# A change to a kernel

A Trainium2 kernel in raw Bass. Each change is traced through the code before it is run; then its result is given, and at the end why.

## The inputs

From the reference program:

~~~python
kernel_name = 'mk_decoder_preln_d1_seqx_r4_e7ee21'
~~~

The reference program's inputs, by name, type and shape:

~~~text
x: float32 [4, 1024, 256]
ctx_1024: float32 [4, 77, 256]
mask_BxSxS2_ik0: int32 [4, 1024, 77]
L0_attn_qkv_w: float32 [768, 256]
L0_attn_qkv_b: float32 [768]
L0_attn_out_w: float32 [256, 256]
L0_attn_out_b: float32 [256]
L0_xattn_Wq: float32 [256, 256]
L0_xattn_bq: float32 [256]
L0_xattn_Wk: float32 [256, 256]
L0_xattn_bk: float32 [256]
L0_xattn_Wv: float32 [256, 256]
L0_xattn_bv: float32 [256]
L0_xattn_Wo: float32 [256, 256]
L0_xattn_bo: float32 [256]
L0_ffn_index_b: int32 [512]
L0_ffn_index_t: int32 [512]
L0_ffn_sw1: float32 [128, 256]
L0_ffn_sb1: float32 [128]
L0_ffn_sw2: float32 [128, 256]
L0_ffn_sb2: float32 [128]
L0_ffn_sw3: float32 [256, 128]
L0_ffn_sb3: float32 [256]
L0_ffn_s_ln_g: float32 [128]
L0_ffn_s_ln_b: float32 [128]
L0_ffn_sg_w: float32 [1, 256]
L0_ffn_sg_b: float32 [1]
L0_ffn_eg_w: float32 [8, 256]
L0_ffn_eg_b: float32 [8]
L0_ffn_exp_bias: float32 [8]
L0_ffn_ew1: float32 [8, 128, 256]
L0_ffn_eb1: float32 [8, 128]
L0_ffn_ew2: float32 [8, 128, 256]
L0_ffn_eb2: float32 [8, 128]
L0_ffn_ew3: float32 [8, 256, 128]
L0_ffn_eb3: float32 [8, 256]
L0_ffn_sel_ln_g: float32 [128]
L0_ffn_sel_ln_b: float32 [128]
~~~

## The kernel

This version passes the check below. Parts that the changes do not touch are left out, as marked.

~~~python
from collections import namedtuple
from contextlib import ExitStack
import concourse.bass as bass
from concourse import mybir
F32 = mybir.dt.float32
BF16 = mybir.dt.bfloat16
I32 = mybir.dt.int32
U32 = mybir.dt.uint32
ALU = mybir.AluOpType
ACT = mybir.ActivationFunctionType
P = 128
NB, S, D = 4, 1024, 256
TPB = S // P
NT = NB * TPB
CH = D // P
NH, HD = 16, 16
HC = NH // CH
HV = HD + 1
RG = 4
KX = 77
HF = 128
NE = 8
MT = 512 // P
EPS = 1e-6
LN_EPS = 1e-5
FAR = 3e38
LOW = 1e30
XSCALE = 1.0 / 16.0
GT = 4
NG = NT // GT
GW = GT * P
AHEAD = 8
BLOCKS = (2, 3, 0, 1)
NS = NT + 5
def wait(eng, sem, value):
    if value > 0:
        eng.wait_ge(sem, value)
def decoder_block(nc, A):
    ctx = ExitStack()
    with ctx:
        def sb(name, shape, dt=F32):
            return ctx.enter_context(nc.sbuf_tensor(name, shape, dt))
        def sem(name):
            return ctx.enter_context(nc.semaphore(name))
# ... lines 45 to 56 left out
        b_v = sb("b_v", [P, D])
        w_out = sb("w_out", [P, CH, D])
        b_out = sb("b_out", [P, D])
        b_xqkv = sb("b_xqkv", [P, 3, CH])
# ... lines 61 to 113 left out
        s_t = sb("s_t", [P, RG, 4, P])
        attn_t = sb("attn_t", [P, 2, CH, P])
        h2 = sb("h2", [P, 2, D])
        h2t = sb("h2t", [P, 2, CH, P])
# ... lines 118 to 124 left out
        def kt(slot, ch):
            return arena[:, slot, ch * GW:(ch + 1) * GW]
        def qall(slot, ch):
            return arena[:, slot, (CH + ch) * GW:(CH + ch + 1) * GW]
        def qpar(slot, ch, par):
            k = 2 * CH + 2 * ch + par
            return arena[:, slot, k * GW:(k + 1) * GW]
        def ksum(slot, ch):
            return arena[:, 2, (CH * slot + ch) * GW:(CH * slot + ch + 1) * GW]
        def qkc(slot, ch):
            k = 2 * CH + CH * slot + ch
            return arena[:, 2, k * GW:(k + 1) * GW]
# ... lines 137 to 190 left out
        sbank = [ctx.enter_context(nc.psum_tensor(f"sbank{i}", [P, 512], F32)) for i in range(RG)]
        bank = [ctx.enter_context(nc.psum_tensor(f"bank{i}", [P, 512], F32)) for i in range(4)]
        ident_in, consts_in = sem("ident_in"), sem("consts_in")
        w_qkv_in, b_qkv_in, w_attn_in, w_x_in, w_ffn_in, w_moe_in = (
            sem(f"{n}_in") for n in ("w_qkv", "b_qkv", "w_attn", "w_x", "w_ffn", "w_moe"))
        x_in = [sem(f"x_in{g}") for g in range(NG)]
        mask_in = [sem(f"mask_in{g}") for g in range(2)]
        rows_stored = [sem(f"rows_stored{g}") for g in range(NG)]
        out_stored = sem("out_stored")
        (t1_done, qk_done, v_done, s_done, ktr_done, st_done, t2_done, sc_done, num_done, den_done, ptr_done,
         rdt_done, out_done, px_done, prep_pe, t3_done, x1_done, x12_done, ztr_done, y_done) = (
            sem(f"pe_{n}") for n in ("t1", "qk", "v", "s", "ktr", "st", "t2", "xscore", "num", "den", "ptr",
                                     "rdt", "out", "px", "prep", "t3", "x1", "x12", "ztr", "y"))
        (s_copied, h1_ready, h1t_ready, ktok_ready, qpar_ready, h2t_ready, exp_done, pt_ready, rdx_ready,
         rdt_ready, prep_act, h3_ready, h3t_ready, hx_ready, th_ready) = (
            sem(f"act_{n}") for n in ("s", "h1", "h1t", "ktok", "qpar", "h2t", "exp", "pt", "rdx", "rdt",
                                      "prep", "h3", "h3t", "hx", "th"))
        (x1_ready, x2_ready, stat_done, mv_ready, s_masked, qk_ready, qkc_ready, ksum_ready, state_ready,
         v_ready, max_done, nmx_ready, attn_ready, den_ready, rden_ready, rsum_done, xmask_ready, prep_dve,
         init_dve, first_stat, mv_first_ready, u_ready, z_ready, zstat_done, zmv_ready, out_ready) = (
            sem(f"dve_{n}") for n in ("x1", "x2", "stat", "mv", "s_masked", "qk", "qkc", "ksum", "state",
# ... lines 212 to 235 left out
        def tok(t):
            return slice((t % GT) * P, (t % GT + 1) * P)
        def starts(t):
            return t % TPB == 0
        def is_tile(t):
            return 0 <= t < NT
        def updates(t):
            return t - t // TPB
        @block.sync
        def _(sp):
            def load(dst, src, done):
                sp.dma_start(dst, src).then_inc(done, 16)
            def wide(name, n=P):
                return A[name].partition_broadcast(n)
            def chunks(name):
                return A[name].rearrange("(c p) n -> p c n", p=P)
# ... lines 252 to 267 left out
            load(ln_b[:, :], A["ln_b"], w_ffn_in)
            for g in range(3, NG):
                load(x[:, g * GT:(g + 1) * GT, :], x_v[g], x_in[g])
            sp.wait_ge(x1_ready, 1)
            load(we_12[:, :, :, :], A["we_12"].rearrange("e (c p) n -> p e c n", p=P), w_moe_in)
            load(we_3[:, :, :], A["we_3"].rearrange("e p n -> p e n"), w_moe_in)
# ... lines 274 to 280 left out
            for t in range(NT):
                sp.wait_ge(x2_ready, t + 1)
                sp.dma_start(rows_v[t], x[:, t, :]).then_inc(rows_stored[t // GT], 16)
            for g in range(NG):
                sp.wait_ge(out_ready, GT * (g + 1))
                sp.dma_start(out_v[g], x[:, g * GT:(g + 1) * GT, :]).then_inc(out_stored, 16)
            sp.wait_ge(out_stored, 16 * NG)
            sp.wait_ge(scattered, 16 * MT)
        @block.tensor
        def _(pe):
            def transpose(dst, src):
                return pe.transpose(dst, src, ident[:, :])
            def tr_h1(t, dst):
                wait(pe, h1_ready, t + 1)
                for ch in range(CH):
                    mm = transpose(dst[:, ch * P:(ch + 1) * P], h1[:, t % 2, ch * P:(ch + 1) * P])
                mm.then_inc(t1_done, 1)
            def qk_block(g, blk, dst):
                wait(pe, h1t_ready, GT * (g + 1))
                cb = BLOCKS[blk]
                for ch in range(CH):
                    mm = pe.matmul(dst[:, :], w_qkv[:, ch, cb * P:(cb + 1) * P], h1t[:, g % 3, ch, :],
                                   start=(ch == 0), stop=(ch == CH - 1))
                mm.then_inc(qk_done, 1)
            def values(t):
                wait(pe, h1t_ready, t + 1)
                for ch in range(CH):
                    mm = pe.matmul(bank[0][:, 0:D], h1t[:, (t // GT) % 3, ch, tok(t)], w_qkv[:, ch, 2 * D:3 * D],
                                   start=(ch == 0), stop=(ch == CH - 1))
                mm.then_inc(v_done, 1)
            def scores(t):
                slot = (t // GT) % 2
                wait(pe, qk_ready, 4 * (t // GT) + 2)
                wait(pe, qpar_ready, 4 * (t // GT + 1))
                wait(pe, s_masked, 2 * t)
                wait(pe, s_copied, 2 * t)
                for ch in range(CH):
                    for par in range(2):
                        for r in range(RG):
                            rows = slice(32 * r, 32 * r + 32)
                            col = (2 * ch + par) * P
                            mm = pe.matmul(sbank[r][:, col:col + P], kt(slot, ch)[rows, tok(t)],
                                           qpar(slot, ch, par)[rows, tok(t)], start=True, stop=True)
                mm.then_inc(s_done, 1)
            def from_state(t):
                slot = (t // GT) % 2
                wait(pe, h1t_ready, min(t + 1 + AHEAD + 1, NT))
                wait(pe, x2_ready, t - 2)
                wait(pe, state_ready, 2 * updates(t - 1) + 2)
                for ch in range(CH):
                    for r in range(RG):
                        rows = slice(32 * r, 32 * r + 32)
                        pe.matmul(bank[3][rows, ch * P:(ch + 1) * P],
                                  state[rows, (t - 1) % 3, ch, :, :].rearrange("p s e -> p (s e)"),
                                  qall(slot, ch)[rows, tok(t)], start=(ch == 0), stop=False, skip_group_check=True)
            def numerators(t):
                wait(pe, h1t_ready, min(t + 1 + AHEAD + 1, NT))
                wait(pe, x2_ready, t - 2)
                first = starts(t)
                wait(pe, s_masked, 2 * t + 2)
                wait(pe, s_pooled, 2 * t + 2)
                wait(pe, v_ready, t + 1)
                for ch in range(CH):
                    for par in range(2):
                        for r in range(RG):
                            head = HC * ch + 2 * r + par
                            v_of = vp[:, t % 3, head // 2, 32 * par:32 * par + 32]
                            mm = pe.matmul(bank[3][32 * r:32 * r + 32, ch * P:(ch + 1) * P], v_of,
                                           s_t[:, r, 2 * ch + par, :], start=(first and ch + par == 0),
                                           stop=(ch + par == 2), skip_group_check=True)
                mm.then_inc(num_done, 1)
            def step(pe, i):
                K, M, B, F, V = i, i - 1, i - 3, i + AHEAD, i + 1
                g = i // GT + 1
                if is_tile(M):
                    scores(M)
                if is_tile(B):
                    wait(pe, h2_ready, B + 1)
                    wait(pe, pt_ready, B)
                    for ch in range(CH):
                        mm = transpose(bank[1][:, ch * P:(ch + 1) * P], h2[:, B % 2, ch * P:(ch + 1) * P])
                    mm.then_inc(t2_done, 1)
                if is_tile(F):
                    wait(pe, x2_ready, i - 3)
                    tr_h1(F, bank[3])
                if g < NG:
                    wait(pe, x1_ready, i - 1)
                    qk_block(g, i % GT, bank[0])
                if is_tile(K):
                    wait(pe, qk_ready, 4 * (K // GT) + 2)
                    if is_tile(B):
                        wait(pe, h2t_ready, B + 1)
                    for ch in range(CH):
                        mm = transpose(bank[1][:, ch * P:(ch + 1) * P], kt((K // GT) % 2, ch)[:, tok(K)])
                    mm.then_inc(ktr_done, 1)
                if is_tile(K):
                    wait(pe, qkc_ready, 2 * (K // GT) + 2)
                    wait(pe, rdt_ready, K)
                    for ch in range(CH):
                        mm = pe.matmul(bank[2][:, ch * HC:(ch + 1) * HC], qkc((K // GT) % 2, ch)[:, tok(K)], head8[:, :],
                                       start=(ch == 0), stop=(ch == CH - 1), skip_group_check=True)
                    mm.then_inc(den_done, 1)
                if is_tile(M) and not starts(M):
                    from_state(M)
                if is_tile(V):
                    wait(pe, qk_ready, min(4 * NG, 4 * g + i % GT + 1))
                    wait(pe, x1_ready, i - 1)
                    values(V)
                if is_tile(K) and (K + 1) % TPB:
                    wait(pe, ktok_ready, K + 1)
                    wait(pe, den_ready, K + 1)
                    wait(pe, v_ready, K + 1)
                    for ch in range(CH):
                        for r in range(RG):
                            col = D + ch * 2 * HD
                            v_of = vp[:, K % 3, RG * ch + r, :].rearrange("p (s e) -> p s e", s=2)[:, :, 0:HD]
                            mm = pe.matmul(bank[2][32 * r:32 * r + 32, col:col + 2 * HD],
                                           k_tok[:, K % 2, ch * P + 32 * r:ch * P + 32 * r + 32], v_of,
                                           start=True, stop=True, skip_group_check=True)
                    mm.then_inc(st_done, 1)
                if is_tile(B):
                    if is_tile(K):
                        wait(pe, ktok_ready, K + 1)
                    wait(pe, h2t_ready, B + 1)
                    off = (B // TPB) * KX
                    for ch in range(CH):
                        mm = pe.matmul(bank[1][:, 0:KX], h2t[:, B % 2, ch, :], w_score[:, ch, off:off + KX],
                                       start=(ch == 0), stop=(ch == CH - 1))
                    mm.then_inc(sc_done, 1)
                if is_tile(M):
                    numerators(M)
                if is_tile(B):
                    wait(pe, exp_done, B + 1)
                    transpose(bank[1][0:KX, 0:P], prob[:, B % 2, :]).then_inc(ptr_done, 1)
                if is_tile(M):
                    wait(pe, attn_ready, M + 1)
                    if is_tile(V):
                        wait(pe, v_ready, V + 1)
                    for ch in range(CH):
                        mm = pe.matmul(bank[0][:, 0:D], attn_t[:, M % 2, ch, :], w_out[:, ch, :],
                                       start=(ch == 0), stop=(ch == CH - 1))
                    mm.then_inc(out_done, 1)
                if is_tile(K):
                    wait(pe, rdx_ready, K + 1)
                    wait(pe, state_ready, 2 * (updates(K) + ((K + 1) % TPB != 0)))
                    for ch in range(CH):
                        mm = transpose(bank[2][:, ch * P:(ch + 1) * P], rdx[:, ch * P:(ch + 1) * P])
                    mm.then_inc(rdt_done, 1)
                if is_tile(B):
                    wait(pe, pt_ready, B + 1)
                    if is_tile(M):
                        wait(pe, attn_ready, M + 1)
                    pe.matmul(bank[3][:, 0:D], prob_t[:, B % 2, :], w_value[0:KX, B // TPB, :], start=True, stop=True)\
                        .then_inc(px_done, 1)
            def prep(pe):
                pe.wait_ge(w_x_in, 16 * 7)
                pe.wait_ge(qk_ready, 4)
                for n, (w, out) in enumerate(((w_xk, 0), (w_xv, 2))):
                    for fo in range(CH):
                        for ec in range(CH):
                            mm = pe.matmul(sbank[out + fo][:, 0:NB * KX], w[:, ec, fo * P:(fo + 1) * P],
                                           ctx_t[:, ec, :], start=(ec == 0), stop=(ec == CH - 1))
                        mm.then_inc(prep_pe, 1)
                for eo in range(CH):
                    pe.wait_ge(prep_act, 2)
                    for fc in range(CH):
                        mm = pe.matmul(sbank[eo][:, 0:NB * KX], w_xq[:, fc, eo * P:(eo + 1) * P],
                                       xk_t[:, fc, :], start=(fc == 0), stop=(fc == CH - 1))
                    mm.then_inc(prep_pe, 1)
                pe.wait_ge(prep_act, 4)
                pe.wait_ge(prep_dve, 1)
                for fc in range(CH):
                    mm = pe.matmul(sbank[2][:, 0:NB * KX], bq_wide[:, fc, :], xk_t[:, fc, :],
                                   start=(fc == 0), stop=(fc == CH - 1))
                mm.then_inc(prep_pe, 1)
                for pr in range(2):
                    if pr:
                        pe.wait_ge(prep_act, 5)
                    for i in range(2):
                        bt = 2 * pr + i
                        for fc in range(CH):
                            mm = pe.matmul(sbank[3 - 3 * pr][0:KX, i * D:(i + 1) * D], xv_t[:, fc, bt * KX:(bt + 1) * KX],
                                           w_xo[:, fc, :], start=(fc == 0), stop=(fc == CH - 1))
                    mm.then_inc(prep_pe, 1)
                pe.wait_ge(prep_act, 6)
                pe.wait_ge(prep_dve, 3)
                pe.matmul(sbank[1][:, 0:D], lnb_wide[:, :], w_3[:, :], start=True, stop=False, skip_group_check=True)
                pe.matmul(sbank[1][:, D:2 * D], mean128[:, :], w_3c[:, :], start=False, stop=True,
                          skip_group_check=True).then_inc(prep_pe, 1)
            def ffn(pe, n):
                if n + 1 < NG:
                    G = n + 1
                    wait(pe, h3_ready, GT * (G + 1))
                    wait(pe, h3t_ready, 2 * G)
                    for ch in range(CH):
                        for j in range(GT):
                            mm = transpose(sbank[ch][:, j * P:(j + 1) * P], h3[:, j, ch * P:(ch + 1) * P])
                    mm.then_inc(t3_done, 1)
                if 0 <= n < NG:
                    wait(pe, h3t_ready, 2 * (n + 1))
                    wait(pe, th_ready, n)
                    wait(pe, z_ready, n)
                    for blk in range(2):
                        for ch in range(CH):
                            mm = pe.matmul(sbank[2 + blk][:, :], w_12[:, ch, blk * HF:(blk + 1) * HF], h3t[:, n % 2, ch, :],
                                           start=(ch == 0), stop=(ch == CH - 1))
                        mm.then_inc((x1_done, x12_done)[blk], 1)
                if 0 <= n - 1 < NG:
                    G = n - 1
                    wait(pe, z_ready, G + 1)
                    wait(pe, zmv_ready, GT * G)
                    for j in range(GT):
# ... lines 493 to 503 left out
            pe.wait_ge(w_qkv_in, 16)
            for blk in range(4):
                qk_block(0, blk, sbank[blk])
            values(0)
            for t in range(GT, AHEAD):
# ... lines 509 to 517 left out
            for i in range(NT + 4):
                step(pe, i)
            pe.wait_ge(x1_ready, NT)
            pe.wait_ge(x2_ready, NT)
            pe.wait_ge(rdt_ready, NT)
            pe.wait_ge(s_masked, 2 * NT)
            pe.wait_ge(s_copied, 2 * NT)
            for n in range(-1, NG + 1):
                ffn(pe, n)
            pe.wait_ge(w_moe_in, 16 * 9)
# ... lines 528 to 562 left out
                    pe.matmul(bank[i][:, 0:2 * HF], onehot_t[:, i, :], be_12[:, :], start=False, stop=True)\
                        .then_inc(gx12_pe, 1)
                if 0 <= i - 1 < MT:
                    pe.wait_ge(gzn_ready, i)
                    if i == 1:
                        pe.wait_ge(be3_ready, 1)
                    else:
                        pe.wait_ge(gznt_ready, i - 1)
                    transpose(sbank[3][:, 0:P], g_zn[:, i - 1, :]).then_inc(gztr_pe, 1)
                if 0 <= i - 2:
                    m = i - 2
                    pe.wait_ge(zsel_ready, m + 1)
                    pe.wait_ge(w3e_ready, 1)
                    for e in range(NE):
                        pe.matmul(bank[m][:, 0:D], zsel[:, m % 2, e, :], we_3[:, e, :], start=(e == 0), stop=False)
                    pe.wait_ge(be3_ready, 1)
                    pe.matmul(bank[m][:, 0:D], onehot_t[:, m, :], be_3[:, :], start=False, stop=True)\
                        .then_inc(gy_pe, 1)
        @block.scalar
        def _(act):
            def copy(dst, src):
                return act.activation(dst, src, ACT.Copy)
            def flat(t):
                return t.rearrange("p c n -> p (c n)")
            def norm_h1(t, mean_rstd, rstd):
                wait(act, t1_done, t - 1)
                act.activation(h1[:, t % 2, :], x[:, t, :], ACT.Identity, bias=mean_rstd, scale=rstd)\
                    .then_inc(h1_ready, 1)
            def evict_h1(t, src):
                wait(act, t1_done, t + 1)
                copy(h1t[:, (t // GT) % 3, :, tok(t)], src[:, 0:D].rearrange("p (c n) -> p c n", c=CH))\
                    .then_inc(h1t_ready, 1)
            def parities(g, ch):
                for par in range(2):
                    wait(act, qk_ready, 4 * g + 3 + ch)
                    wait(act, s_done, GT * (g - 1))
                    act.activation(qpar(g % 2, ch, par), qall(g % 2, ch), ACT.Identity, scale=parity[:, par:par + 1])\
                        .then_inc(qpar_ready, 1)
            def step(act, i):
                K, M, B, F = i, i - 1, i - 3, i + AHEAD
                g, blk = i // GT + 1, i % GT
                if is_tile(F):
                    if i == 0:
                        act.wait_ge(first_chain, 12)
                        norm_h1(F, nr_first[:, AHEAD:AHEAD + 1], r_first[:, AHEAD:AHEAD + 1])
                    else:
                        wait(act, nr_ready, i)
                        norm_h1(F, nr[:, i - 1, 0:1], rr[:, i - 1, 0:1])
                if is_tile(M):
                    for r in range(2):
                        wait(act, s_done, M + 1)
                        wait(act, num_done, M)
                        copy(flat(s_t[:, r, :, :]), sbank[r][:, :]).then_inc(s_copied, 1)
                if is_tile(B):
                    wait(act, t2_done, B + 1)
                    wait(act, sc_done, B - 1)
                    copy(flat(h2t[:, B % 2]), bank[1][:, 0:D]).then_inc(h2t_ready, 1)
                if is_tile(F):
                    evict_h1(F, bank[3])
                if is_tile(K):
                    wait(act, ktr_done, K + 1)
                    wait(act, st_done, updates(K - 1))
                    copy(k_tok[:, K % 2, :], bank[1][:, 0:D]).then_inc(ktok_ready, 1)
                if g < NG and blk >= 2:
                    parities(g, blk - 2)
                if is_tile(B):
                    wait(act, nmx_ready, B + 1)
                    wait(act, ptr_done, B - 1)
                    wait(act, rsum_done, B - 1)
                    act.activation(prob[:, B % 2, :], sc[:, B % 2, :], ACT.Exp, bias=nmx[:, B % 2:B % 2 + 1], scale=XSCALE,
                                   accum_out=psum_[:, B % 2:B % 2 + 1]).then_inc(exp_done, 1)
                    wait(act, ptr_done, B + 1)
                    wait(act, px_done, B - 1)
                    copy(prob_t[:, B % 2, :], bank[1][0:KX, 0:P]).then_inc(pt_ready, 1)
                if is_tile(K):
                    wait(act, rden_ready, K + 1)
                    wait(act, rdt_done, K)
                    copy(rdx[:, :].rearrange("p (h e) -> p h e", e=HD),
                         rden[:, K % 2, :].unsqueeze(2).to_broadcast([P, NH, HD])).then_inc(rdx_ready, 1)
                    wait(act, rdt_done, K + 1)
                    wait(act, attn_ready, K - 1)
                    copy(rden_t[:, K % 2, :], bank[2][:, 0:D]).then_inc(rdt_ready, 1)
            def prep(act):
                act.wait_ge(w_x_in, 16 * 7)
                for n, (dst, i) in enumerate(((xk_t, 1), (xv_t, 2))):
                    for fo in range(CH):
                        act.wait_ge(prep_pe, 2 * n + fo + 1)
                        act.activation(dst[:, fo, :], sbank[2 * n + fo][:, 0:NB * KX], ACT.Identity,
                                       bias=b_xqkv[:, i, fo:fo + 1]).then_inc(prep_act, 1)
                for eo in range(CH):
                    act.wait_ge(prep_pe, 5 + eo)
                    copy(w_score[:, eo, :], sbank[eo][:, 0:NB * KX]).then_inc(prep_act, 1)
                act.wait_ge(prep_pe, 7)
                copy(c_score[:, :], sbank[2][:, 0:NB * KX]).then_inc(prep_act, 1)
            def norm_h3(G):
                for j in range(GT):
                    t = GT * G + j
                    s = t + 4
                    wait(act, nr_ready, s + 1)
                    wait(act, t3_done, G)
                    wait(act, x2_ready, t + 1)
                    act.activation(h3[:, j, :], x[:, t, :], ACT.Identity, bias=nr[:, s, 2:3], scale=rr[:, s, 2:3])\
                        .then_inc(h3_ready, 1)
            def ffn(act, n):
                if n + 1 < NG:
                    G = n + 1
                    for ch in range(CH):
                        wait(act, t3_done, G + 1)
                        wait(act, x12_done, G - 1)
                        copy(h3t[:, G % 2, ch, :], sbank[ch][:, :]).then_inc(h3t_ready, 1)
                if n + 2 < NG:
                    norm_h3(n + 2)
                if 0 <= n < NG:
                    wait(act, x1_done, n + 1)
                    wait(act, u_ready, n)
                    act.activation(hx, sbank[2][:, :], ACT.Identity, bias=hb_1[:, 0:1], scale=0.5).then_inc(hx_ready, 1)
                    wait(act, z_ready, n)
                    act.wait_ge(hx_ready, n + 1)
                    act.activation(th, hx, ACT.Tanh).then_inc(th_ready, 1)
            act.dma_start(w_qkv[:, :, :], A["w_qkv"].rearrange("(c p) n -> p c n", p=P)).then_inc(w_qkv_in, 16)
            act.dma_start(causal[:, :], A["causal"]).then_inc(consts_in, 16)
            act.dma_start(parity[:, :], A["parity"]).then_inc(consts_in, 16)
            act.dma_start(own_wide[:, :], A["own_head"]).then_inc(consts_in, 16)
            act.dma_start(iota8[:, :], A["iota8"]).then_inc(consts_in, 16)
            act.dma_start(w_out[:, :, :], A["w_out"].rearrange("(c p) n -> p c n", p=P)).then_inc(w_attn_in, 16)
            act.dma_start(b_out[:, :], A["b_out"].partition_broadcast(P)).then_inc(w_attn_in, 16)
            for h in range(2):
                for j in range(GT):
                    t = GT * h + j
                    act.wait_ge(first_chain, 4 * (h + 1))
                    norm_h1(t, nr_first[:, t:t + 1], r_first[:, t:t + 1])
                    if j >= 1:
                        evict_h1(t - 1, bank[2 + (t - 1) % 2])
                evict_h1(GT * h + GT - 1, bank[2 + (GT - 1) % 2])
            act.wait_ge(consts_in, 16 * 4)
            parities(0, 0)
            parities(0, 1)
            prep(act)
            for i in range(NT + 4):
                step(act, i)
            norm_h3(0)
            for n in range(-1, NG):
                ffn(act, n)
            act.wait_ge(be3_pe, 1)
            act.activation(we_3[:, :, :], we_3[:, :, :], ACT.Identity, scale=ln_g[:, 1:2]).then_inc(w3e_ready, 1)
            for m in range(MT):
# ... lines 709 to 728 left out
        def _(dve):
            def heads(t):
                return t.rearrange("p (a s e) -> p a s e", s=2, e=HD)
            def qk_evict(n, src):
                g, blk = n // 4, n % 4
                wait(dve, qk_done, n + 1)
                wait(dve, s_done, GT * (g - 1))
                wait(dve, num_done, GT * (g - 2))
                cb = BLOCKS[blk]
                dst = kt(g % 2, blk) if blk < 2 else qall(g % 2, blk - 2)
                dve.tensor_scalar(dst, src[:, :], b_qk[:, cb:cb + 1], EPS, ALU.add, ALU.max).then_inc(qk_ready, 1)
            def v_evict(t):
                wait(dve, v_done, t + 1)
                wait(dve, num_done, t - 2)
                v_of = vp[:, t % 3].rearrange("p a (s e) -> p a s e", s=2)[:, :, :, 0:HD]
                dve.tensor_tensor(v_of, heads(bank[0][:, 0:D]), heads(b_v[:, :]), ALU.add).then_inc(v_ready, 1)
            def sum_keys(g, ch):
                wait(dve, qk_ready, 4 * g + ch + 1)
                wait(dve, ksum_ready, 2 * g + ch - 1)
                wait(dve, qkc_ready, 2 * g - 2)
                before = 0.0 if g % 2 == 0 else ksum((g - 1) % 2, ch)[:, GW - 1:GW]
                dve.tensor_tensor_scan(ksum(g % 2, ch), kt(g % 2, ch), zero1[:, 0:1].to_broadcast([P, GW]), before,
                                       ALU.add, ALU.add).then_inc(ksum_ready, 1)
            def by_queries(g, ch):
                wait(dve, qk_ready, 4 * g + 3 + ch)
                wait(dve, ksum_ready, 2 * g + ch + 1)
                wait(dve, den_done, GT * (g - 1))
                dve.tensor_tensor(qkc(g % 2, ch), ksum(g % 2, ch), qall(g % 2, ch), ALU.mult).then_inc(qkc_ready, 1)
            def new_state(t):
                u = updates(t)
                wait(dve, st_done, u + 1)
                wait(dve, num_done, t - 2)
                wait(dve, state_ready, 2 * u)
                added = bank[2][:, D:D + CH * 2 * HD].rearrange("p (c s e) -> p c s e", c=CH, s=2)
                for par in range(2):
                    own = parity[:, par:par + 1]
                    now = state[:, t % 3, :, par, :]
                    if starts(t):
                        dve.tensor_scalar(now, added[:, :, par, :], own, None, ALU.mult).then_inc(state_ready, 1)
                    else:
                        dve.scalar_tensor_tensor(out=now, in0=added[:, :, par, :], scalar=own,
                                                 in1=state[:, (t - 1) % 3, :, par, :], op0=ALU.mult, op1=ALU.add)\
                            .then_inc(state_ready, 1)
            def step(dve, i):
                K, M, X1, B, X2, V, L = i, i - 1, i - 2, i - 3, i - 4, i + 1, i + AHEAD + 1
                g = i // GT + 1
                if is_tile(X1):
                    wait(dve, out_done, X1 + 1)
                    wait(dve, x_biased, X1 + 1)
                    dve.tensor_tensor(x[:, X1, :], bank[0][:, 0:D], x[:, X1, :], ALU.add).then_inc(x1_ready, 1)
                norms = []
                if is_tile(L):
                    norms.append((0, L))
                if is_tile(X1):
                    norms.append((1, X1))
                if is_tile(X2):
                    norms.append((2, X2))
                    wait(dve, px_done, X2 + 1)
                    wait(dve, rsum_done, X2 + 1)
                    dve.scalar_tensor_tensor(out=x[:, X2, :], in0=bank[3][:, 0:D], scalar=rsum[:, X2 % 2:X2 % 2 + 1],
                                             in1=x[:, X2, :], op0=ALU.mult, op1=ALU.add).then_inc(x2_ready, 1)
                if is_tile(M):
                    for r in range(2, RG):
                        wait(dve, s_done, M + 1)
                        wait(dve, num_done, M)
                        dve.tensor_tensor(s_t[:, r, :, :], sbank[r][:, :].rearrange("p (s q) -> p s q", s=4),
                                          causal[:, :].unsqueeze(1).to_broadcast([P, 4, P]), ALU.mult)\
                            .then_inc(s_masked, 1)
                for k, t in norms:
                    if k == 0:
                        wait(dve, x_in[t // GT], 16)
                    elif k == 1:
                        wait(dve, x1_ready, t + 1)
                    else:
                        wait(dve, x2_ready, t + 1)
                    wait(dve, mv_ready, i)
                    last = dve.bn_stats(stats[:, k, :], x[:, t, :])
                if norms:
                    last.then_inc(stat_done, 1)
                    wait(dve, stat_done, i + 1)
                    for k, t in norms:
                        last = dve.bn_aggr(mv[:, i, k, :], stats[:, k, :])
                    last.then_inc(mv_ready, 1)
                if i % GT == GT - 1 and i // GT < NG:
                    G = i // GT
                    wait(dve, xbias_ready, G - 1)
                    dve.tensor_scalar(xbias[:, G % 2, :, :], xmask[:, GT * G:GT * (G + 1), :], 0, -FAR,
                                      ALU.is_equal, ALU.mult).then_inc(xmask_ready, 1)
                if g < NG:
                    qk_evict(4 * g + i % GT, bank[0])
                if is_tile(K):
                    wait(dve, den_done, K + 1)
                    wait(dve, rden_ready, K)
                    dve.tensor_scalar(den[:, :], bank[2][:, 0:NH], EPS, None, ALU.max).then_inc(den_ready, 1)
                if is_tile(V):
                    v_evict(V)
                if is_tile(K):
                    wait(dve, den_ready, K + 1)
                    wait(dve, rdx_ready, K - 1)
                    dve.reciprocal(rden[:, K % 2, :], den[:, :]).then_inc(rden_ready, 1)
                if is_tile(B):
                    dve.wait_ge(init_pool, 1)
                    dve.wait_ge(sc_done, B + 1)
                    wait(dve, exp_done, B - 1)
                    dve.wait_ge(xbias_ready, B // GT + 1)
                    dve.tensor_tensor_reduce(sc[:, B % 2, :], bank[1][:, 0:KX], xbias[:, (B // GT) % 2, B % GT, :], 1.0, -LOW,
                                             ALU.add, ALU.max, mx[:, B % 2:B % 2 + 1]).then_inc(max_done, 1)
                if is_tile(K) and (K + 1) % TPB:
                    new_state(K)
                if is_tile(B):
                    wait(dve, max_done, B + 1)
                    dve.tensor_scalar(nmx[:, B % 2:B % 2 + 1], mx[:, B % 2:B % 2 + 1], -XSCALE, None, ALU.mult)\
                        .then_inc(nmx_ready, 1)
                if is_tile(M):
                    wait(dve, num_done, M + 1)
                    wait(dve, rdt_ready, M + 1)
                    wait(dve, out_done, M - 1)
                    dve.tensor_tensor(attn_t[:, M % 2, :, :].rearrange("p c n -> p (c n)"), bank[3][:, 0:D],
                                      rden_t[:, M % 2, :], ALU.mult).then_inc(attn_ready, 1)
                if is_tile(B):
                    wait(dve, exp_done, B + 1)
                    dve.reciprocal(rsum[:, B % 2:B % 2 + 1], psum_[:, B % 2:B % 2 + 1]).then_inc(rsum_done, 1)
                if g < NG:
                    if i % GT in (1, 2):
                        sum_keys(g, i % GT - 1)
                    if i % GT == 3:
                        for ch in range(CH):
                            by_queries(g, ch)
            def prep(dve):
                dve.wait_ge(w_x_in, 16 * 7)
                dve.tensor_copy(bq_wide[:, :, :], b_xqkv[:, 0, :].unsqueeze(2).to_broadcast([P, CH, P]))\
                    .then_inc(prep_dve, 1)
                dve.wait_ge(w_ffn_in, 16 * 7)
                dve.tensor_copy(lnb_wide[:, :], ln_b[:, 0:1].to_broadcast([P, P])).then_inc(prep_dve, 1)
                dve.tensor_scalar(hb_1[:, :], b_12[:, 0:1], 0.5, None, ALU.mult)
                dve.tensor_scalar(w_3c[:, :], w_3[:, :], ln_g[:, 0:1], None, ALU.mult).then_inc(prep_dve, 1)
                for pr in range(2):
                    dve.wait_ge(prep_pe, 8 + pr)
                    for i in range(2):
                        last = dve.tensor_tensor(w_value[:, 2 * pr + i, :], sbank[3 - 3 * pr][0:KX, i * D:(i + 1) * D],
                                                 b_xo[:, :], ALU.add)
                    last.then_inc(prep_dve, 1)
                dve.wait_ge(prep_pe, 10)
                dve.tensor_tensor(y_bias[:, :], sbank[1][:, 0:D], b_3[:, :], ALU.add)
                dve.tensor_tensor(w_3c[:, :], w_3c[:, :], sbank[1][:, D:2 * D], ALU.subtract).then_inc(prep_dve, 1)
            def y_evict(G):
                for j in range(GT):
                    t = GT * G + j
                    wait(dve, y_done, t + 2 - t % 2)
                    wait(dve, zr_ready, G + 1)
                    wait(dve, x2_biased, G + 1)
                    dve.scalar_tensor_tensor(out=x[:, t, :], in0=bank[1 + j // 2][:, (j % 2) * D:(j % 2 + 1) * D],
                                             scalar=z_r[:, G % 2, j:j + 1], in1=x[:, t, :], op0=ALU.mult, op1=ALU.add)\
                        .then_inc(out_ready, 1)
            def ffn(dve, n):
                if 0 <= n - 2:
                    y_evict(n - 2)
                if 0 <= n < NG:
                    wait(dve, th_ready, n + 1)
                    dve.scalar_tensor_tensor(out=hx, in0=th, scalar=1.0, in1=hx, op0=ALU.add, op1=ALU.mult)\
                        .then_inc(u_ready, 1)
                    wait(dve, x12_done, n + 1)
                    wait(dve, u_ready, n + 1)
                    wait(dve, y_done, GT * (n - 1))
                    dve.scalar_tensor_tensor(out=z_t[:, n % 2, :], in0=sbank[3][:, :], scalar=b_12[:, 1:2], in1=hx,
                                             op0=ALU.add, op1=ALU.mult).then_inc(z_ready, 1)
                if 0 <= n - 1 < NG:
                    G = n - 1
                    for j in range(GT):
                        wait(dve, ztr_done, G + 1)
                        wait(dve, zmv_ready, GT * G)
                        dve.bn_stats(z_stats[:, j, :], bank[0][:, j * P:(j + 1) * P]).then_inc(zstat_done, 1)
                    for j in range(GT):
                        wait(dve, zstat_done, GT * G + j + 1)
                        wait(dve, zve_ready, G)
                        dve.bn_aggr(z_mv[:, j, :], z_stats[:, j, :]).then_inc(zmv_ready, 1)
            def first_stats_of(lo, hi):
                for t in range(lo, hi):
                    dve.wait_ge(x_in[t // GT], 16)
                    dve.bn_stats(first_stats[:, t, :], x[:, t, :]).then_inc(first_stat, 1)
                for t in range(lo, hi):
                    dve.wait_ge(first_stat, t + 1)
                    dve.bn_aggr(mv_first[:, t, :], first_stats[:, t, :]).then_inc(mv_first_ready, 1)
# ... lines 912 to 917 left out
            for n in range(4):
                qk_evict(n, sbank[n])
            v_evict(0)
            for ch in range(CH):
# ... lines 922 to 933 left out
            for i in range(NT + 4):
                step(dve, i)
            for n in range(NG + 2):
                ffn(dve, n)
            dve.wait_ge(w_moe_in, 16 * 9)
# ... lines 939 to 963 left out
            def then_wait(ins, n=1):
                links[0] += n
                ins.then_inc(gate_chain, n)
                dve.wait_ge(gate_chain, links[0])
# ... lines 968 to 989 left out
            for i in range(MT + 3):
# ... lines 991 to 1000 left out
                if i == 0:
# ... lines 1002 to 1004 left out
                    then_wait(dve.tensor_tensor(mix[:, :, :], pair_e[:, :, :],
                                                pair_r[:, :].unsqueeze(2).to_broadcast([P, MT, 2]), ALU.mult))
                    dve.wait_ge(out_stored, 16 * NG)
                    for m in range(MT):
                        dve.wait_ge(gathered_out[m], 16)
# ... lines 1010 to 1046 left out
        def _(pool):
# ... lines 1048 to 1062 left out
            def step(pool, i):
# ... lines 1064 to 1078 left out
                if is_tile(X1):
                    wait(pool, t2_done, X1 - 1)
                    wait(pool, x1_ready, X1 + 1)
                    pool.tensor_scalar(h2[:, X1 % 2, :], x[:, X1, :], nm[:, i, 1:2], rr[:, i, 1:2], ALU.add, ALU.mult)\
                        .then_inc(h2_ready, 1)
# ... lines 1084 to 1086 left out
                if i % GT == GT - 1 and i // GT < NG:
                    G = i // GT
# ... lines 1089 to 1095 left out
            def ffn(pool, n):
                if 0 <= n < NG:
                    wait(pool, h3_ready, GT * (n + 1))
                    wait(pool, rows_stored[n], 16 * GT)
# ... lines 1100 to 1102 left out
                if 0 <= n - 1 < NG:
                    G = n - 1
# ... lines 1105 to 1125 left out
            for i in range(NT + 4):
                step(pool, i)
            for n in range(NG + 1):
                ffn(pool, n)
            pool.wait_ge(idx_ready, 2)
# ... lines 1131 to 1135 left out
            pool.tensor_tensor(g_rstd[:, :], g_var[:, :], neg_half[:, 0:MT], ALU.pow).then_inc(grstd_ready, 1)
            pool.wait_ge(out_stored, 16 * NG)
            for m in range(MT):
                pool.indirect_dma_start(out=g_of[:, m, :], out_offset=None, in_=A["out"],
# ... lines 1140 to 1151 left out
def kernel(**inputs):
# ... lines 1153 to 1158 left out
    both = lambda n, axis=1: np.concatenate([a[n + "1"], a[n + "2"]], axis=axis)
    arrays = {
# ... lines 1161 to 1164 left out
        "b_v": a["L0_attn_qkv_b"][2 * D:],
        "w_out": t(a["L0_attn_out_w"]),
        "b_out": a["L0_attn_out_b"],
        "ctx_t": t(a["ctx_1024"].reshape(NB * KX, D)),
# ... lines 1169 to 1193 left out
        "iota8": np.tile(np.arange(NE, dtype=np.float32), (P, 1)),
# ... lines 1195 to 1197 left out
    A = {k: nc.dram_tensor(f"in_{k}", v.shape, mybir.dt.from_np(v.dtype), kind="ExternalInput").ap()
         for k, v in arrays.items()}
    A["rows"] = nc.dram_tensor("rows", (NB * S, 2 * D), F32, kind="Internal").ap()
    A["out"] = nc.dram_tensor("out_0", (NB * S, D), F32, kind="ExternalOutput").ap()
# ... lines 1202 to 1205 left out
~~~

## The check

Each version is built for the chip and then run in the instruction-level simulator with its race detector on. The run must end, and the outputs must be finite and agree with the reference within bounds. A version can fail by a data race, a semaphore race, a deadlock, NaN or inf, wrong values, a read of memory that it has not written, or a refusal by the build. The simulator fills memory that was never written with NaN and refuses most reads of bytes that still belong to an earlier tile. The race detector takes semaphore waits and drains, with what follows from them, as order. Queue order serves between TensorE's matmuls and transposes, except in the row-tile case below; on another engine it does not order a compute instruction's write after an earlier compute instruction's read, whatever the distance. It also counts as data races, when nothing orders them, two engines on one PSUM bank and 32-partition quadrant, reads included; two matmuls from different row tiles of one tiling mode into one bank and quadrant; and two Pool instructions in which different Q7 cores both read or both write the same 16 partitions, the cores being counted from each operand's start partition. A wait on an engine's compute instruction covers its earlier compute instructions. Most reads of SBUF or PSUM bytes last written under another tensor's name are refused, padding included.

## Change 1, to the kernel above

~~~diff
--- before.py
+++ after.py
@@ -363,9 +363,6 @@
                 if is_tile(F):
                     wait(pe, x2_ready, i - 3)
                     tr_h1(F, bank[3])
-                if g < NG:
-                    wait(pe, x1_ready, i - 1)
-                    qk_block(g, i % GT, bank[0])
                 if is_tile(K):
                     wait(pe, qk_ready, 4 * (K // GT) + 2)
                     if is_tile(B):
@@ -383,7 +380,7 @@
                 if is_tile(M) and not starts(M):
                     from_state(M)
                 if is_tile(V):
-                    wait(pe, qk_ready, min(4 * NG, 4 * g + i % GT + 1))
+                    wait(pe, qk_ready, min(4 * NG, 4 * g + i % GT))
                     wait(pe, x1_ready, i - 1)
                     values(V)
                 if is_tile(K) and (K + 1) % TPB:
@@ -407,25 +404,29 @@
                         mm = pe.matmul(bank[1][:, 0:KX], h2t[:, B % 2, ch, :], w_score[:, ch, off:off + KX],
                                        start=(ch == 0), stop=(ch == CH - 1))
                     mm.then_inc(sc_done, 1)
+                if g < NG:
+                    wait(pe, v_ready, V + 1)
+                    qk_block(g, i % GT, bank[0])
                 if is_tile(M):
                     numerators(M)
                 if is_tile(B):
                     wait(pe, exp_done, B + 1)
                     transpose(bank[1][0:KX, 0:P], prob[:, B % 2, :]).then_inc(ptr_done, 1)
-                if is_tile(M):
-                    wait(pe, attn_ready, M + 1)
-                    if is_tile(V):
-                        wait(pe, v_ready, V + 1)
-                    for ch in range(CH):
-                        mm = pe.matmul(bank[0][:, 0:D], attn_t[:, M % 2, ch, :], w_out[:, ch, :],
-                                       start=(ch == 0), stop=(ch == CH - 1))
-                    mm.then_inc(out_done, 1)
                 if is_tile(K):
                     wait(pe, rdx_ready, K + 1)
                     wait(pe, state_ready, 2 * (updates(K) + ((K + 1) % TPB != 0)))
                     for ch in range(CH):
                         mm = transpose(bank[2][:, ch * P:(ch + 1) * P], rdx[:, ch * P:(ch + 1) * P])
                     mm.then_inc(rdt_done, 1)
+                if is_tile(M):
+                    wait(pe, attn_ready, M + 1)
+                    if is_tile(V):
+                        wait(pe, v_ready, V + 1)
+                    wait(pe, qk_ready, min(4 * NG, 4 * g + i % GT + 1))
+                    for ch in range(CH):
+                        mm = pe.matmul(bank[0][:, 0:D], attn_t[:, M % 2, ch, :], w_out[:, ch, :],
+                                       start=(ch == 0), stop=(ch == CH - 1))
+                    mm.then_inc(out_done, 1)
                 if is_tile(B):
                     wait(pe, pt_ready, B + 1)
                     if is_tile(M):
@@ -623,8 +624,6 @@
                     wait(act, ktr_done, K + 1)
                     wait(act, st_done, updates(K - 1))
                     copy(k_tok[:, K % 2, :], bank[1][:, 0:D]).then_inc(ktok_ready, 1)
-                if g < NG and blk >= 2:
-                    parities(g, blk - 2)
                 if is_tile(B):
                     wait(act, nmx_ready, B + 1)
                     wait(act, ptr_done, B - 1)
@@ -642,6 +641,8 @@
                     wait(act, rdt_done, K + 1)
                     wait(act, attn_ready, K - 1)
                     copy(rden_t[:, K % 2, :], bank[2][:, 0:D]).then_inc(rdt_ready, 1)
+                if g < NG and blk >= 2:
+                    parities(g, blk - 2)
             def prep(act):
                 act.wait_ge(w_x_in, 16 * 7)
                 for n, (dst, i) in enumerate(((xk_t, 1), (xv_t, 2))):
@@ -814,8 +815,6 @@
                     wait(dve, xbias_ready, G - 1)
                     dve.tensor_scalar(xbias[:, G % 2, :, :], xmask[:, GT * G:GT * (G + 1), :], 0, -FAR,
                                       ALU.is_equal, ALU.mult).then_inc(xmask_ready, 1)
-                if g < NG:
-                    qk_evict(4 * g + i % GT, bank[0])
                 if is_tile(K):
                     wait(dve, den_done, K + 1)
                     wait(dve, rden_ready, K)
@@ -839,6 +838,8 @@
                     wait(dve, max_done, B + 1)
                     dve.tensor_scalar(nmx[:, B % 2:B % 2 + 1], mx[:, B % 2:B % 2 + 1], -XSCALE, None, ALU.mult)\
                         .then_inc(nmx_ready, 1)
+                if g < NG:
+                    qk_evict(4 * g + i % GT, bank[0])
                 if is_tile(M):
                     wait(dve, num_done, M + 1)
                     wait(dve, rdt_ready, M + 1)
~~~

### Trace

1. Hunks in order.
   - PE: `qk_block(g, i % GT, bank[0])` and its `wait(pe, x1_ready, i - 1)` leave the spot after `tr_h1`.
   - PE: the `values(V)` wait on `qk_ready` drops from `4*g + i%GT + 1` to `4*g + i%GT`.
   - PE: `qk_block` reappears after the score matmul with `wait(pe, v_ready, V + 1)`. The out projection (bank 0) moves behind the rdx transposes (bank 2) and gains a `qk_ready` wait.
   - ACT: `parities` moves to the end of the step.
   - DVE: `qk_evict` moves from before `den` to after `nmx`, so after `v_evict`.

2. Counts. NT = 32, NG = 8. Four prologue evictions give `qk_ready` 4, and each step i < 28 adds one, so it is 4+i = 4g+i%4 before step i's eviction. At i=0 that is 4, at i=13 (g=4) it is 17, and at i=28 the `min` gives 32. `v_ready` is 1 after the prologue and i+2 after step i's `v_evict`, which is V+1. All three new or changed values match.

3. Bank 0, middle trip i=13. Does each PE write follow the previous read?
   - `values(14)` waits `qk_ready` 17 (step 12's block read) and `x1_ready` 12 (tile 11, the out product of step 12).
   - `qk_block(4,1)` waits `v_ready` 15, which is `v_evict(14)`.
   - The out product for tile 12 waits `qk_ready` 18, which is this block's eviction.
   - Next step's `values` waits `x1_ready` 13, which is that product's read.
   
   Every transition on the bank is closed by a semaphore.

4. First trip. `values(1)` at i=0 waits `qk_ready` 4, and bank 0 still holds `values(0)`. Is `v_evict(0)` covered? Before it, PE passes `wait(pe, qkc_ready, 2 * (K // GT) + 2)`, value 2. Those increments come from `by_queries(0, ch)`; the printed loop `for ch in range(CH):` starts after `v_evict(0)`, its body left out. The products need `sum_keys`, so nothing printed places them earlier, and a wait covers earlier instructions of that engine.

5. Last trips. At i=28..30 no `qk_block` is issued, `qk_ready` stays 32, and `v_ready` guards the out product. At i=31 there is no V. The out product for tile 30 waits `attn_ready` 31; that `attn` follows the DVE read of tile 29's product in the same step, so the read is covered.

6. Could the new order deadlock? DVE in one step runs x1, x2, masks, den, `v_evict`, rden, max, new_state, nmx, `qk_evict`, attn, rsum.
   - PE supplies den, values, st, sc, then qk in a compatible order; `qk_block` needs only `v_evict`, already ahead of it on DVE.
   - The `prob` transpose needs exp, exp needs `nmx_ready`, and nmx precedes `qk_evict`.
   - The rdx transposes need `rdx_ready`, which on ACT follows the `prob_t` copy and hence `ptr_done`, earlier on PE.
   - attn needs `num_done` and `rdt_ready` M+1, the latter from the previous step.
   - The out product needs attn and qk, both on DVE without needing it.
   - `parities` waits `qk_ready` 4g+3+ch, which is this step's count at blk = 2+ch.
   
   No cycle appears.

7. Consumers of the later results. `sum_keys` (i%4 = 1, 2) and `by_queries` (i%4 = 3) still sit after `qk_evict`. `scores(4m)` at step 4m+1 needs `qpar_ready` 4m+4, finished at ACT step 4m−1. `ktr` at step 4m needs `qk_ready` 4m+2, and 4m+4 exist.

8. Overwrites of `kt` and `qall`. At i%4 = 0, `scores` and `from_state` of tile i−1 still read slot g%2. Both precede `qk_block` on PE, so `qk_done` covers them, now with more instructions behind it. `by_queries(g-2)` and `parities(g-2)` reads reach PE through `qkc_ready` and `qpar_ready`, then `qk_done`. Vacated `h1t` groups are rewritten only after `t1_done` of a later `tr_h1`.

9. What leaned on the removed early `x1_ready` wait? `ktr` writes bank 1, guarded by `pt_ready`, `h2t_ready` and, through sc or st, `ktok_ready`. Den writes bank 2, guarded by `rdt_ready` K. `from_state` has its own `x2_ready`, `h1t_ready` and `state_ready`. None needs it.

10. Does moving the out product after rdt lose cover? `rdt_done` no longer covers it, but `attn_t` reuse waits `out_done` M−1 and x1 waits `out_done` X1+1. The rdx transposes keep `rdx_ready` (after den and rden) and `state_ready`. Bank 3's px keeps `attn_ready`.

11. No operand or shape changes, so legality is untouched, and every semaphore keeps a single incrementing engine. The riskiest new access is `values(1)` over bank 0 at i=0, closed by the `qkc_ready` wait; in steady state the out product over the qk block is closed by the added `qk_ready` wait. The forecast is a pass, with residual doubt in the partly omitted prologue.

Verdict before the run: it passes the check (chance of passing: 90 in 100).

### Result

The version passed the check.

## Why change 1 passed

A near version failed with a data race:

~~~text
PsumBankConflict: PSUM bank conflict (core 0): PE WRITE(bank0) and the earlier DVE READ(bank0) both use PSUM bank 4, partitions 0-31, and nothing orders them: the earlier instruction is DVE instruction #48 and engine PE is only synchronized with DVE instructions through #47.
[cut]
~~~

From that version to this one:

~~~diff
--- before.py
+++ after.py
@@ -381,4 +381,5 @@
                     from_state(M)
                 if is_tile(V):
+                    wait(pe, qk_ready, min(4 * NG, 4 * g + i % GT))
                     wait(pe, x1_ready, i - 1)
                     values(V)
~~~

It could most easily have broken at step i=1. `values(2)` on PE overwrites `bank[0]` after `qk_block(1, 0)` of step 0, whose result `qk_evict` now reads late, after `new_state`. The line that keeps it right is `wait(pe, qk_ready, min(4 * NG, 4 * g + i % GT))`: value 5, which only that fifth eviction brings.

No other wait does this at i=1. `wait(pe, x1_ready, i - 1)` asks 0, and at step 0 M is -1, so no out product waits for the eviction. From i=2 the previous step's out product has already waited on `qk_ready`.

The near version lacks that line and fails on PSUM bank 4, which is `bank[0]` after four `sbank` tensors. The message leaves PE synchronized through DVE #47. Likely #47 is the second `new_state(0)` instruction, reached by `wait(pe, state_ready, ...)` with value 2, and #48 is `qk_evict(4, bank[0])`, next in step 0 since B is no tile.

The deciding rule is that two engines on one bank and quadrant need an order. The message applies it, and the Trainium skill's PSUM page says such an overlap raises an error on the chip.

The trace in hindsight. Step 2's count and step 3's first item carry the result: the wait equals the evictions made before the step. But in step 3's middle trip, i=13, that wait is redundant, since the out product of step 12 had already waited for the same eviction. Step 4 ran i=0 and no step ran i=1, the trip where the line alone holds the order; step 11 then named `values(1)` as the riskiest access. Step 4 leans on partly left-out prologue lines for `by_queries(0, ch)`. The pass settles its doubt, and the deadlock question of step 6, for the simulator.

To carry over. When work sharing a PSUM bank is reordered in a software pipeline, run each early trip in which a stage is still absent: a wait that later trips get from that stage may there rest on one line.
